# A change to a kernel

A Trainium2 kernel in raw Bass. Each change is traced through the code before it is run; then its result is given, and at the end why.

## The inputs

From the reference program:

~~~python
kernel_name = 'mk_decoder_preln_d4_seqx_r8_c445e1'
~~~

The reference program's inputs, by name, type and shape:

~~~text
x: float32 [32, 56, 128]
ctx_1024: float32 [32, 1500, 128]
mask_Bx1x1xS2_ff0: float32 [32, 1, 1, 1500]
L0_attn_key: float32 [2, 256, 128]
L0_attn_value: float32 [2, 256, 128]
L0_attn_in_proj_weight: float32 [384, 128]
L0_attn_out_proj_weight: float32 [128, 128]
L0_xattn_ln_m_w: float32 [128]
L0_xattn_ln_m_b: float32 [128]
L0_xattn_ln_l_w: float32 [128]
L0_xattn_ln_l_b: float32 [128]
L0_xattn_Wq: float32 [128, 512]
L0_xattn_Wkv: float32 [128, 1024]
L0_xattn_Wout: float32 [512, 128]
L0_ffn_Wr: float32 [8, 128]
L0_ffn_W1: float32 [8, 128, 512]
L0_ffn_b1: float32 [8, 512]
L0_ffn_Wo: float32 [512, 128]
L0_ffn_bo: float32 [128]
L0_ffn_gamma: float32 [128]
L0_ffn_beta: float32 [128]
L1_attn_time_maa_x: float32 [128]
L1_attn_time_maa_w: float32 [128]
L1_attn_time_maa_k: float32 [128]
L1_attn_time_maa_v: float32 [128]
L1_attn_time_maa_r: float32 [128]
L1_attn_time_maa_g: float32 [128]
L1_attn_time_maa_w1: float32 [128, 160]
L1_attn_time_maa_w2: float32 [5, 32, 128]
L1_attn_time_decay: float32 [128]
L1_attn_time_decay_w1: float32 [128, 64]
L1_attn_time_decay_w2: float32 [64, 128]
L1_attn_time_faaaa: float32 [2, 64]
L1_attn_Wr: float32 [128, 128]
L1_attn_Wk: float32 [128, 128]
L1_attn_Wv: float32 [128, 128]
L1_attn_Wg: float32 [128, 128]
L1_attn_Wo: float32 [128, 128]
L1_attn_ln_w: float32 [128]
L1_attn_ln_b: float32 [128]
L1_xattn_Wq: float32 [128, 128]
L1_xattn_bq: float32 [128]
L1_xattn_Wkv: float32 [128, 256]
L1_xattn_bkv: float32 [256]
L1_xattn_Wp: float32 [128, 128]
L1_xattn_bp: float32 [128]
L1_ffn_centroids: float32 [8, 128]
L1_ffn_ln_g: float32 [8, 128]
L1_ffn_ln_b: float32 [8, 128]
L1_ffn_w1: float32 [8, 128, 512]
L1_ffn_b1: float32 [8, 512]
L1_ffn_w2: float32 [8, 512, 128]
L1_ffn_b2: float32 [8, 128]
L2_attn_W_dt: float32 [128, 128]
L2_attn_b_dt: float32 [128]
L2_attn_W_B: float32 [16, 128]
L2_attn_W_C: float32 [16, 128]
L2_attn_A_log: float32 [128, 16]
L2_attn_D: float32 [128]
L2_xattn_w_cq: float32 [128]
L2_xattn_b_cq: float32 []
L2_xattn_w_c: float32 [128]
L2_xattn_b_c: float32 []
L2_xattn_w_q: float32 [128]
L2_xattn_b_q: float32 []
L2_xattn_W_l: float32 [128, 512]
L2_xattn_b_l: float32 [128]
L2_ffn_ln1_weight: float32 [128]
L2_ffn_ln1_bias: float32 [128]
L2_ffn_ln2_weight: float32 [128]
L2_ffn_ln2_bias: float32 [128]
L2_ffn_qkv_weight: float32 [192, 128]
L2_ffn_proj_weight: float32 [128, 128]
L2_ffn_router_weight: float32 [8, 128]
L2_ffn_moe_w1: float32 [8, 128, 256]
L2_ffn_moe_w2: float32 [8, 256, 128]
L3_attn_norm_scale: float32 [128]
L3_attn_wq: float32 [128, 16, 64]
L3_attn_wk: float32 [128, 16, 64]
L3_attn_wv: float32 [128, 16, 64]
L3_attn_w_out: float32 [16, 64, 128]
L3_attn_b_out: float32 [128]
L3_xattn_W: float32 [128, 256]
L3_xattn_b: float32 [128]
L3_ffn_w_gate: float32 [128, 16]
L3_ffn_w_noise: float32 [128, 16]
L3_ffn_W1: float32 [16, 128, 256]
L3_ffn_b1: float32 [16, 256]
L3_ffn_W2: float32 [16, 256, 128]
L3_ffn_b2: float32 [16, 128]
~~~

## The kernel

This version passes the check below. Parts that the changes do not touch are left out, as marked.

~~~python
from contextlib import ExitStack, contextmanager
import numpy as np
import concourse.bass as bass
from concourse import mybir
F32 = mybir.dt.float32
ALU = mybir.AluOpType
ACT = mybir.ActivationFunctionType
AX = mybir.AxisListType
BATCH, SEQ, D = 32, 56, 128
PAIRS = BATCH // 2
PT = 2 * SEQ
TOK = BATCH * SEQ
GROUP = 4
GT = GROUP * PT
CTX, TILES = 1500, 12
TP = CTX // TILES
BANKC = 4 * TP
# ... lines 18 to 24 left out
        def sb(label, shape):
            return es.enter_context(nc.sbuf_tensor(f"{name}_{label}", shape, F32))
# ... lines 27 to 31 left out
def bc(ap, shape):
    return ap.to_broadcast(shape)
# ... lines 34 to 38 left out
def normalise(nc, g, name, rounds, gain=None, shift=None):
    x, h_n, h_t, sq, ident, half = g["x"], g["h_n"], g["h_t"], g["sq"], g["ident"], g["half"]
    full = [PT, PAIRS, D]
    with stage(nc, name, "loaded summed mean centred squared sumsq var rstd normed turned copied") as (s, sb, ps):
        sums, mean, ssq, var, rstd = (sb(f"s{k}", [PT, PAIRS]) for k in range(5))
        aff = sb("affine", [D, 2])
        turn = ps("turn", [D, 4, 512])
        with nc.Block() as block:
# ... lines 47 to 53 left out
            def _(v):
                for k, (kind, eps) in enumerate(rounds):
# ... lines 56 to 64 left out
                        v.tensor_tensor(h_n[:], src[:], bc(mean[:, :, None], full), ALU.subtract).then_inc(s["centred"], 1)
# ... lines 66 to 69 left out
                    v.tensor_scalar(var[:], ssq[:], 1.0 / D, eps, ALU.mult, ALU.add).then_inc(s["var"], 1)
                    v.wait_ge(s["rstd"], n)
                    v.tensor_tensor(h_n[:], src[:], bc(rstd[:, :, None], full), ALU.mult).then_inc(s["normed"], 1)
            @block.gpsimd
            def _(pool):
                for k in range(len(rounds)):
                    pool.wait_ge(s["var"], k + 1)
                    pool.tensor_tensor(rstd[:], var[:], half[0:PT, 0:PAIRS], ALU.pow).then_inc(s["rstd"], 1)
            @block.scalar
            def _(act):
                centred = 0
                for k, (kind, eps) in enumerate(rounds):
                    if kind == "layer":
                        centred += 1
                        act.wait_ge(s["centred"], centred)
# ... lines 85 to 93 left out
                for b in range(4):
                    act.wait_ge(s["turned"], b + 1)
                    act.activation(h_t[:, b * GT:(b + 1) * GT], turn[:, b, 0:GT], ACT.Identity,
                                   scale=aff[:, 0:1] if gain is not None else 1.0,
                                   bias=aff[:, 1:2] if shift is not None else 0.0).then_inc(s["copied"], 1)
# ... lines 99 to 105 left out
HEADS = 16
# ... lines 107 to 118 left out
def softmax_vector(v, s, n, R, scores, mask, pr, mx, ls, rl):
# ... lines 120 to 124 left out
    v.tensor_reduce(mx, pr, AX.X, ALU.max).then_inc(s["rowmax"], 1)
    v.wait_ge(s["rowmax"], n)
    v.tensor_tensor(pr, pr, bc(mx[:, :, None], full), ALU.subtract).then_inc(s["shifted"], 1)
    v.wait_ge(s["probs"], n)
    v.tensor_reduce(ls, pr, AX.X, ALU.add).then_inc(s["rowsum"], 1)
    v.wait_ge(s["rowsum"], n)
    v.reciprocal(rl, ls).then_inc(s["inverse"], 1)
def turn_probs(pe, s, n, R, scores, pr, ident):
    pe.wait_ge(s["probs"], n)
    for h in range(HEADS):
        mm = pe.transpose(scores[0:R, h // 4, (h % 4) * R:(h % 4 + 1) * R], pr[:, h, :], ident[0:R, 0:R])
    mm.then_inc(s["turned"], 1)
def narrow_attention(nc, g, name, R, count, src, mask, scale, wqkv, wo_add, order=None):
    ident, h_t, x = g["ident"], g["h_t"], g["x"]
    last = "o_copied" if order else "done"
    names = ("loaded projected evacuated staged_q staged_k staged_h v_ready v_copied scores masked rowmax shifted "
             "probs rowsum inverse turned pt_act pt_vec pv o_ready o_turned o_copied out_ready done out2 added")
    with stage(nc, name, names) as (s, sb, ps):
# ... lines 143 to 145 left out
        pr = sb("pr", [R, HEADS, R]); pt = sb("pt", [R, HEADS, R]); on = sb("on", [R, D]); ot = sb("ot", [D, R])
        mx = sb("mx", [R, HEADS]); ls = sb("ls", [R, HEADS]); rl = sb("rl", [R, HEADS])
        o_t = sb("o_t", [D, TOK]) if order else None
        scores = ps("scores", [D, 4, 512]); pv = ps("pv", [D, 512]); mi = ps("mi", [D, 3, 512])
        with nc.Block() as block:
# ... lines 151 to 155 left out
            def _(pe):
# ... lines 157 to 164 left out
                with pe.Fori(0, count) as i:
# ... lines 166 to 176 left out
                    mm.then_inc(s["pv"], 1)
                    wait(pe, s, n, "o_ready")
                    pe.transpose(mi[:, 1, 0:R], on[:], ident[0:R, 0:R]).then_inc(s["o_turned"], 1)
# ... lines 180 to 182 left out
                if order:
                    pe.wait_ge(s["o_copied"], count)
                    for t in range(PAIRS):
# ... lines 186 to 189 left out
            def _(act):
                for b in range(8):
                    act.wait_ge(s["projected"], b + 1)
                    dst = (q_t if b < 4 else k_t)[:, (b % 4) * GT:(b % 4 + 1) * GT]
                    act.activation(dst, scores[:, b % 4, 0:GT], ACT.Copy, scale=scale if b < 4 else 1.0)\
# ... lines 195 to 197 left out
                with act.Fori(0, count) as i:
                    n = i + 1
                    act.wait_ge(s[last], i)
                    act.activation(src.fixed(hs), src.part(h_t, i), ACT.Copy).then_inc(s["staged_h"], 1)
                    act.activation(src.fixed(qs), src.part(q_t, i), ACT.Copy).then_inc(s["staged_q"], 1)
                    wait(act, s, n, "v_ready")
                    act.activation(vs[:], mi[0:R, 0, 0:D], ACT.Copy).then_inc(s["v_copied"], 1)
                    wait(act, s, n, "shifted")
                    act.activation(pr[:], pr[:], ACT.Exp).then_inc(s["probs"], 1)
                    wait(act, s, n, "turned")
                    act.activation(pt[:, 0:8, :].rearrange("k (a b) q -> k a (b q)", a=2), scores[0:R, 0:2, 0:4 * R], ACT.Copy)\
                        .then_inc(s["pt_act"], 1)
                    wait(act, s, n, "o_turned")
                    if order:
                        act.activation(order(o_t, i), mi[:, 1, 0:R].rearrange("d (b t) -> d b t", t=BATCH), ACT.Copy)\
                            .then_inc(s["o_copied"], 1)
                    else:
                        act.activation(ot[:], mi[:, 1, 0:R], ACT.Copy).then_inc(s["o_copied"], 1)
            @block.vector
            def _(v):
                v.wait_ge(s["evacuated"], 8)
                v.wait_ge(s["loaded"], 64)
                with v.Fori(0, count) as i:
                    n = i + 1
                    v.wait_ge(s[last], i)
                    v.tensor_tensor(src.heads(kb), src.all_heads(k_t, i), src.mask(hm), ALU.mult).then_inc(s["staged_k"], 1)
                    softmax_vector(v, s, n, R, scores, mk, pr[:], mx[:], ls[:], rl[:])
                    wait(v, s, n, "turned")
                    v.tensor_copy(pt[:, 8:16, :].rearrange("k (a b) q -> k a (b q)", a=2), scores[0:R, 2:4, 0:4 * R])\
                        .then_inc(s["pt_vec"], 1)
                    wait(v, s, n, "pv", "inverse")
                    v.tensor_tensor(on.rearrange("q (h e) -> q h e", h=HEADS), pv[0:R, 0:D].rearrange("q (h e) -> q h e", h=HEADS),
                                    bc(rl[:, :, None], [R, HEADS, 8]), ALU.mult).then_inc(s["o_ready"], 1)
# ... lines 231 to 237 left out
def l0_attention(nc, g, a):
    normalise(nc, g, "n0", [("layer", 1e-5)])
    narrow_attention(nc, g, "a0", PT, PAIRS, PairTokens, g["consts"]["causal_mask"], 8 ** -0.5,
                     a["L0_attn_in_proj_weight"], a["L0_attn_out_proj_weight"])
def rounds(eng, body):
    body(0)
    with eng.Fori(1, PAIRS - 1) as i:
        body(i)
    body(PAIRS - 1)
def l0_cross(nc, g, a):
    normalise(nc, g, "n1", [("layer", 1e-5), ("layer", 1e-5)], a["L0_xattn_ln_l_w"], a["L0_xattn_ln_l_b"])
    ident, ones, x, h_t, half = g["ident"], g["ones"], g["x"], g["h_t"], g["half"]
    QH, C, S = 8, 4, SEQ
    names = ("loaded negb heads heads_copied q_made q_act q_vec ctx0 ctx1 stats mv var rstd centred z_ready "
             "lat_ready q_ready turned freed0 freed1 scores max_ctx max_lat negmax probs sums inverse diag pl pv ol_copied mixed "
             "o_norm o_ready out_ready done")
    with stage(nc, "x0", names) as (s, sb, ps):
# ... lines 255 to 286 stand in the diff
                for dst, drm in ((wqt[:], a["L0_xattn_wq_t"]), (wkt[:], a["L0_xattn_wk_t"]), (wv[:], a["L0_xattn_wv"]), (wout[:], a["L0_xattn_wout"]),
                                 (ab[:, 0:1], a["L0_xattn_ln_m_w"]), (ab[:, 1:2], a["L0_xattn_ln_m_b"])):
                    sp.dma_start(dst, drm).then_inc(s["loaded"], 16)
                def body(i):
                    for j in range(2):
                        if not (isinstance(i, int) and i == 0):
                            sp.wait_ge(s["centred"], cnt(i, j, 1, -1))
                        sp.dma_start(cx[j][:], a["ctx"][bass.ds(i * 2 + j, 1), :, :, :].rearrange("o p t d -> (o p) t d")).then_inc(s[f"ctx{j}"], 16)
                rounds(sp, body)
            @block.tensor
            def _(pe):
                pe.wait_ge(s["loaded"], 96)
                for h in range(QH):
                    mm = pe.matmul(sc[:, h // 4, (h % 4) * D:(h % 4 + 1) * D], wqt[:, h, :], wkt[:, h, :], start=True, stop=True)
                mm.then_inc(s["heads"], 1)
                pe.wait_ge(s["heads_copied"], 1)
                for k in range(4 * QH):
                    if k >= 2:
                        pe.wait_ge(s["q_act" if k % 2 == 0 else "q_vec"], k // 2)
                    pe.matmul(sc[:, k % 2, 0:GT], mh[:, k // 4, :], h_t[:, (k % 4) * GT:(k % 4 + 1) * GT], start=True, stop=True)\
                        .then_inc(s["q_made"], 1)
# ... lines 308 to 332 stand in the diff
                    return mm
                def front(i, j, b):
                    def turn_context(bank):
                        for t in range(4):
                            mm = pe.transpose(bank[:, t * TP:(t + 1) * TP], z[j][:, 4 * b + t, :], ident[0:TP, 0:TP])
                        return mm
                    def latents(bank):
                        pe.transpose(bank[0:S, C * S:C * S + D], lt[j][:], ident[:])
                        for c in range(C):
                            mm = pe.matmul(bank[0:PT, c * S:(c + 1) * S], ql[j][:, 2 * c:2 * c + 2, :], lt[j][:], start=True, stop=True)
                        if j == 1 and not (isinstance(i, int) and i == 0):
                            mm = pair_out(i - 1, bank)
                        return mm
                    if b == 0:
                        pe.wait_ge(s["z_ready"], cnt(i, j, 1, 1))
                    if b < 3:
                        group(*front_group(i, j, b), turn_context)
                    else:
# ... lines 351 to 357 stand in the diff
                    elif not (isinstance(i, int) and i == 0 and j == 0):
                        if c == 0:
# ... lines 360 to 365 stand in the diff
                        if turned is not None and b < 2:
                            turned(b)
                    mm.then_inc(s["scores"], 1)
                def body(i):
                    for j in range(2):
                        first = isinstance(i, int) and i == 0 and j == 0
                        last = isinstance(i, int) and i == PAIRS - 1 and j == 1
                        before = (i, 0) if j else (i - 1, 1)
                        after = after_of(i, j)
# ... lines 375 to 433 stand in the diff
                act.wait_ge(s["heads"], 1)
                act.activation(mh.rearrange("k (a b) d -> k a (b d)", a=2), sc[:, 0:2, :], ACT.Copy, scale=64 ** -0.5).then_inc(s["heads_copied"], 1)
                for k in range(0, 4 * QH, 2):
                    act.wait_ge(s["q_made"], k + 1)
                    act.activation(q[:, k // 4, (k % 4) * GT:(k % 4 + 1) * GT], sc[:, 0, 0:GT], ACT.Copy).then_inc(s["q_act"], 1)
                act.wait_ge(s["q_act"], 2 * QH)
                act.wait_ge(s["q_vec"], 2 * QH)
                act.wait_ge(s["negb"], 1)
                def stage_queries(i, j):
                    cols = bass.ds((i * 2 + j) * S, S)
                    act.activation(lt[j][:], h_t[:, cols], ACT.Identity, bias=ab[:, 2:3]).then_inc(s["lat_ready"], 1)
                    act.activation(ql[j][:], q[:, :, cols], ACT.Copy)
                    act.activation(qz[j][:], q[:, :, cols], ACT.Identity, scale=ab[:, 0:1]).then_inc(s["q_ready"], 1)
                def shift_sums(i, j):
                    act.wait_ge(s["o_norm"], cnt(i, j, 1, 1))
                    act.activation(o1[:], o1[:], ACT.Identity, bias=ab[:, 1:2]).then_inc(s["o_ready"], 1)
                def exps(i, j, c):
# ... lines 451 to 468 stand in the diff
                    ins.then_inc(s["freed0"], 1)
                stage_queries(0, 0)
                front_copies(0, 0, 0)
                front_copies(0, 0, 2)
                exps(0, 0, 0)
                def body(i):
                    for j in range(2):
                        first = isinstance(i, int) and i == 0 and j == 0
# ... lines 477 to 520 stand in the diff
                v.wait_ge(s["loaded"], 96)
                v.tensor_scalar(ab[:, 2:3], ab[:, 1:2], -1.0, None, ALU.mult).then_inc(s["negb"], 1)
                for k in range(1, 4 * QH, 2):
                    v.wait_ge(s["q_made"], k + 1)
# ... lines 525 to 546 stand in the diff
                    v.tensor_tensor(x[:, i, :], turn[0:PT, bank, OUT:OUT + D], x[:, i, :], ALU.add).then_inc(s["done"], 1)
                def front_context(i, j):
                    group_ready(*front_group(i, j, 1))
                    v.tensor_copy(zt[:, BANKC:2 * BANKC], turn[:, 1, 0:BANKC]).then_inc(s["freed1"], 1)
                def front_latents(i, j):
                    group_ready(*front_group(i, j, 3))
# ... lines 553 to 561 stand in the diff
                    ins.then_inc(s["freed1"], 1)
                def maxima(i, j, c):
                    first = isinstance(i, int) and i == 0 and j == 0
                    v.wait_ge(s["scores"], cnt(i, j, C, c + 1))
                    if not (first and c < 2):
                        v.wait_ge(s["probs"], cnt(i, j, C, c - 1))
                    if not (first and c == 0):
                        v.wait_ge(s["negmax"], cnt(i, j, C, c))
# ... lines 570 to 581 stand in the diff
                def body(i):
                    for j in range(2):
                        first = isinstance(i, int) and i == 0 and j == 0
# ... lines 585 to 626 stand in the diff
ROUTE_STEPS = "r_logits r_max r_best r_order r_first r_picked "
def norm_vector(v, s, n, y, sq, st, size, eps):
    shape = list(y.shape)
    v.tensor_reduce(st[0], y, AX.X, ALU.add).then_inc(s["n_sum"], 1)
    wait(v, s, n, "n_sum")
    v.tensor_scalar(st[1], st[0], 1.0 / size, None, ALU.mult).then_inc(s["n_mean"], 1)
    wait(v, s, n, "n_mean")
    v.tensor_tensor(y, y, bc(st[1][:, :, None], shape), ALU.subtract).then_inc(s["n_centred"], 1)
# ... lines 635 to 637 left out
    v.tensor_reduce(st[2], sq, AX.X, ALU.add).then_inc(s["n_sumsq"], 1)
# ... lines 639 to 641 left out
    v.tensor_tensor(y, y, bc(st[4][:, :, None], shape), ALU.mult).then_inc(s["n_normed"], 1)
# ... lines 643 to 645 left out
def argmax_vector(v, s, n, p, value, top, rank, earlier, picked):
    shape = list(value.shape)
    v.tensor_reduce(top, value, AX.X, ALU.max).then_inc(s[p + "_max"], 1)
    wait(v, s, n, p + "_max")
    v.tensor_tensor(rank, value, bc(top[:, :, None], shape), ALU.is_equal).then_inc(s[p + "_best"], 1)
    wait(v, s, n, p + "_best")
    v.tensor_tensor(rank, rank, bc(earlier[0:shape[0], None, :], shape), ALU.mult).then_inc(s[p + "_order"], 1)
    wait(v, s, n, p + "_order")
    v.tensor_reduce(top, rank, AX.X, ALU.max).then_inc(s[p + "_first"], 1)
    wait(v, s, n, p + "_first")
    v.tensor_tensor(picked, rank, bc(top[:, :, None], shape), ALU.is_equal).then_inc(s[p + "_picked"], 1)
def l0_ffn(nc, g, a):
    normalise(nc, g, "n2", [("layer", 1e-5)])
    ident, x, h_n, h_t, C = g["ident"], g["x"], g["h_n"], g["h_t"], g["consts"]
    names = ("loaded staged picked_t mask_t spread masked inner gelu outer sum1 sum2 gained shifted done "
             + NORM_STEPS + ROUTE_STEPS)
    with stage(nc, "f0", names) as (s, sb, ps):
# ... lines 663 to 670 left out
        with nc.Block() as block:
# ... lines 672 to 679 left out
            def _(pe):
                pe.wait_ge(s["loaded"], 144)
                with pe.Fori(0, 4) as c:
# ... lines 683 to 688 left out
                    for t in range(GROUP):
                        mm = pe.transpose(spread[0:EXPERTS, 0, t * PT:(t + 1) * PT],
                                          oh[:, t, :], ident[0:PT, 0:PT])
# ... lines 692 to 709 left out
            def _(act):
                with act.Fori(0, 4) as c:
                    n = c + 1
                    act.wait_ge(s["done"], c)
                    act.activation(hs[:], h_t[:, bass.ts(c, GT)], ACT.Copy).then_inc(s["staged"], 1)
                    wait(act, s, n, "picked_t")
                    act.activation(oht[:], spread[0:EXPERTS, 0, 0:GT], ACT.Copy).then_inc(s["mask_t"], 1)
# ... lines 717 to 747 left out
def l1_attention(nc, g, a):
    normalise(nc, g, "n3", [("layer", 1e-5)])
    ident, x, h_t = g["ident"], g["x"], g["h_t"]
# ... lines 751 to 753 left out
    with stage(nc, "r1", names) as (s, sb, ps):
# ... lines 755 to 765 left out
        with nc.Block() as block:
# ... lines 767 to 775 left out
            def _(pe):
                pe.wait_ge(s["loaded"], 256)
                with pe.Fori(0, PAIRS) as i:
# ... lines 779 to 807 left out
                    pe.transpose(lo[:, 1, 0:PT], flat(y), ident[0:PT, 0:PT]).then_inc(s["y_turned"], 1)
# ... lines 809 to 834 left out
            def _(v):
# ... lines 836 to 839 left out
                with v.Fori(0, PAIRS) as i:
# ... lines 841 to 861 left out
                    for l, m in enumerate(HALVES):
                        shape = [D, 2, 64 // (2 * m), 2 * m]
# ... lines 864 to 895 left out
def l1_cross(nc, g, a):
    normalise(nc, g, "n4", [("layer", 1e-5)])
    ident, ones, x, h_t = g["ident"], g["ones"], g["x"], g["h_t"]
    C, S, KV = HEADS * SEQ // D, SEQ, 6
    TURNS = KV + 3 * C
# ... lines 901 to 903 left out
    with stage(nc, "x1", names) as (s, sb, ps):
# ... lines 905 to 907 left out
        pr = [sb(f"pr{k}", [D, CTX]) for k in range(3)]; pt = sb("pt", [TP, TILES, C * D])
        mx = sb("mx", [D, 2]); nm = sb("nm", [D, 2]); l = sb("l", [D, C]); rl = sb("rl", [D, C]); dg = sb("dg", [D, C * D])
        o1 = sb("o1", [D, 4, SEQ]); ub = sb("ub", [D, S]); ut = sb("ut", [D, PT]); acc = sb("acc", [PT, D])
        sc = ps("sc", [D, 6, 512]); turn = ps("turn", [D, 2, 512])
        oz, spread, out = sc[:, 3, :], sc[:, 4, :], sc[:, 5, :]
        def cnt(i, j, per, k):
            return i * (2 * per) + (j * per + k)
        with nc.Block() as block:
# ... lines 916 to 932 left out
            def _(pe):
# ... lines 934 to 937 left out
                def group(i, j, k, emit):
                    n = TURNS * j + k
                    if not (isinstance(i, int) and i == 0 and n < 2):
                        pe.wait_ge(s[f"freed{n % 2}"], i * TURNS + n // 2)
                    emit(turn[:, n % 2, :]).then_inc(s["turned"], 1)
                def copied(i, j, k):
                    n = TURNS * j + k
                    pe.wait_ge(s["freed0"], i * TURNS + (n + 1) // 2)
                    pe.wait_ge(s["freed1"], i * TURNS + n // 2)
# ... lines 947 to 949 left out
                def body(i):
                    for j in range(2):
                        first = isinstance(i, int) and i == 0 and j == 0
# ... lines 953 to 964 left out
                        def score(c, turned=None):
                            if c >= 2:
                                pe.wait_ge(s["masked"], cnt(i, j, C, c - 1))
                            elif c == 0 and not first:
                                pe.wait_ge(s["masked"], cnt(i, j, C, 0))
                            elif not first:
                                pe.wait_ge(s["oz_copied"], cnt(i, j, 1, 0))
                                pe.wait_ge(s["o_norm"], cnt(i, j, 1, 0))
                                if j == 0:
                                    pe.wait_ge(s["out_sum"], i)
                            for b in range(3):
                                mm = pe.matmul(sc[:, 3 * (c % 2) + b, 0:BANKC], qb[j].rearrange("d h t -> d (h t)")[:, c * D:(c + 1) * D],
                                               kt[:, b * BANKC:(b + 1) * BANKC], start=True, stop=True)
                                if turned is not None and b < 2:
                                    turn_group(turned, b)
                            mm.then_inc(s["scores"], 1)
                        def turn_group(c, b):
                            def tiles(bank):
                                for t in range(4):
                                    mm = pe.transpose(bank[0:TP, t * D:(t + 1) * D], pr[c % 3][:, (4 * b + t) * TP:(4 * b + t + 1) * TP], ident[:])
                                return mm
                            if b == 0:
                                pe.wait_ge(s["probs"], cnt(i, j, C, c + 1))
                            group(i, j, KV + 3 * c + b, tiles)
# ... lines 989 to 1013 left out
            def _(act):
# ... lines 1015 to 1018 left out
                def body(i):
                    for j in range(2):
                        first = isinstance(i, int) and i == 0 and j == 0
# ... lines 1022 to 1029 left out
                        def exps(c):
                            act.wait_ge(s["negmax"], cnt(i, j, C, c + 1))
                            if c == 0 and not first:
                                act.wait_ge(s["inverse"], cnt(i, j, 1, 0))
                            act.activation(pr[c % 3][:], pr[c % 3][:], ACT.Exp, bias=nm[:, c % 2:c % 2 + 1], accum_out=l[:, c:c + 1]).then_inc(s["probs"], 1)
# ... lines 1035 to 1058 left out
            def _(v):
# ... lines 1060 to 1066 left out
                def body(i):
                    for j in range(2):
                        first = isinstance(i, int) and i == 0 and j == 0
# ... lines 1070 to 1077 left out
                        def maxima(c):
                            v.wait_ge(s["scores"], cnt(i, j, C, c + 1))
                            if c == 0:
                                v.wait_ge(s[f"mask{j}"], i * 16 + 16)
                            if c >= 3:
                                v.wait_ge(s["turned"], cnt(i, j, TURNS, KV + 3 * (c - 2)))
                            elif not first:
                                v.wait_ge(s["turned"], cnt(i, j, TURNS, 0))
                            if not (first and c < 2):
                                v.wait_ge(s["probs"], cnt(i, j, C, c - 1))
                            apart(v)
                            v.tensor_tensor_reduce(pr[c % 3].rearrange("q (a b) -> q a b", a=3), sc[:, 3 * (c % 2):3 * (c % 2) + 3, 0:BANKC],
                                                   mk[j].rearrange("q (a b) -> q a b", a=3), 1.0, -3.0e38, ALU.add, ALU.max, mx[:, c % 2:c % 2 + 1])\
                                .then_inc(s["masked"], 1)
                            v.wait_ge(s["masked"], cnt(i, j, C, c + 1))
                            v.tensor_scalar(nm[:, c % 2:c % 2 + 1], mx[:, c % 2:c % 2 + 1], -1.0, None, ALU.mult).then_inc(s["negmax"], 1)
# ... lines 1094 to 1121 left out
def l1_ffn(nc, g, a):
    normalise(nc, g, "n5", [("layer", 1e-5)])
    ident, x, h_n, h_t, C = g["ident"], g["x"], g["h_n"], g["h_t"], g["consts"]
# ... lines 1125 to 1246 left out
def l2_attention(nc, g, a):
    normalise(nc, g, "n6", [("layer", 1e-5)])
    ident, x, h_t = g["ident"], g["x"], g["h_t"]
# ... lines 1250 to 1348 left out
def l2_cross(nc, g, a):
    normalise(nc, g, "n7", [("layer", 1e-5)])
    ident, ones, x, h_t, csum = g["ident"], g["ones"], g["x"], g["h_t"], g["ctx_sum"]
# ... lines 1352 to 1354 left out
    with stage(nc, "x2", names) as (s, sb, ps):
# ... lines 1356 to 1358 left out
        mx = sb("mx", [SEQ, 1]); nm = sb("nm", [SEQ, 1]); l = sb("l", [SEQ, 1]); il = sb("il", [SEQ, 1]); dg = sb("dg", [SEQ, SEQ])
        pvs = sb("pvs", [D, SEQ]); own = sb("own", [SEQ, 1]); row = sb("row", [1, SEQ]); r1 = sb("r1", [1, 4]); wc = sb("wc", [D, SEQ]); q2c = sb("q2c", [D, 1])
        acc = sb("acc", [PT, D])
        sc = ps("sc", [D, 3, 512]); turn = ps("turn", [D, 2, 512]); pv = ps("pv", [D, 512]); mi = ps("mi", [D, 512]); out = ps("out", [D, 512])
        with nc.Block() as block:
# ... lines 1364 to 1432 left out
            def _(v):
# ... lines 1434 to 1438 left out
                with v.Fori(0, PAIRS) as i:
                    for j in range(2):
# ... lines 1441 to 1469 left out
                        last = v.tensor_scalar(feat[:, 3, oc], feat[:, 0, oc], q2c[:, 0:1], None, ALU.mult)
# ... lines 1471 to 1476 left out
def l2_ffn(nc, g, a):
    ident, x, h_n, h_t, C = g["ident"], g["x"], g["h_n"], g["h_t"], g["consts"]
    with ExitStack() as es:
# ... lines 1480 to 1494 left out
        with stage(nc, "m2", names) as (s, sb, ps):
# ... lines 1496 to 1501 left out
            with nc.Block() as block:
# ... lines 1503 to 1547 left out
                def _(v):
                    v.wait_ge(s["loaded"], 64)
                    with v.Fori(0, 4) as c:
# ... lines 1551 to 1573 left out
                        for e in range(EXPERTS):
                            v.wait_ge(s["outer"], c * EXPERTS + (e + 1))
                            for t in range(GROUP):
                                part = outer[0:PT, e % 2, t * D:(t + 1) * D]
                                if e == 0:
                                    last = v.tensor_scalar(y[:, t, :], part, gt[:, t, e:e + 1], None, ALU.mult)
# ... lines 1580 to 1589 left out
def l3_attention(nc, g, a):
    normalise(nc, g, "n9", [("layer", 1e-5), ("rms", 1e-6)], a["L3_scale"])
    ident, x, h_t = g["ident"], g["x"], g["h_t"]
    names = ("loaded staged_h qk qk_copied v_ready v_copied scores masked rowmax shifted probs rowsum inverse turned "
             "pt_act pt_vec pv o_ready o_turned o_copied out_ready out_sum done")
    R, BLOCKS = PT, 8
# ... lines 1596 to 1598 left out
        pr = sb("pr", [R, HEADS, R]); pt = sb("pt", [R, HEADS, R]); on = sb("on", [R, 1024]); ot = sb("ot", [D, BLOCKS, R]); acc = sb("acc", [R, D])
        mx = sb("mx", [R, HEADS]); ls = sb("ls", [R, HEADS]); rl = sb("rl", [R, HEADS])
# ... lines 1601 to 1830 left out
def build(nc, a, out, consts, only=None):
    with ExitStack() as es:
        def sb(label, shape):
            return es.enter_context(nc.sbuf_tensor(label, shape, F32))
# ... lines 1835 to 1895 left out
~~~

## The check

Each version is built for the chip and then run in the instruction-level simulator with its race detector on. The run must end, and the outputs must be finite and agree with the reference within bounds. A version can fail by a data race, a semaphore race, a deadlock, NaN or inf, wrong values, a read of memory that it has not written, or a refusal by the build. The simulator fills memory that was never written with NaN and refuses most reads of bytes that still belong to an earlier tile.

## Change 1, to the kernel above

~~~diff
--- before.py
+++ after.py
@@ -255,32 +255,43 @@
         wqt = sb("wq_t", [64, QH, D]); wkt = sb("wk_t", [64, QH, D]); wv = sb("wv", [D, 512]); wout = sb("wout", [D, C, D])
         ab = sb("gain_shift", [D, 3]); mh = sb("heads", [D, QH, D]); q = sb("q", [D, QH, TOK])
         cx = [sb(f"ctx{j}", [TP, TILES, D]) for j in range(2)]; z = [sb(f"z{j}", [TP, TILES, D]) for j in range(2)]
-        bst = sb("bst", [TP, TILES, 6]); mv = sb("mv", [TP, TILES, 2]); rstd = sb("rstd", [TP, TILES, 1])
+        bst = sb("bst", [TP, TILES, 6]); mv = [sb(f"mv{j}", [TP, TILES, 2]) for j in range(2)]; rstd = sb("rstd", [TP, TILES, 1])
         zt = sb("z_t", [D, CTX]); lt = [sb(f"lat_t{j}", [D, S]) for j in range(2)]; ln = [sb(f"lat{j}", [S, D]) for j in range(2)]
         ql = [sb(f"q_lat{j}", [D, QH, S]) for j in range(2)]; qz = [sb(f"q_ctx{j}", [D, QH, S]) for j in range(2)]
-        pr = [sb(f"pr{k}", [PT, CTX + S]) for k in range(3)]; sl = sb("lat_scores", [PT, C, S]); pt = sb("pt", [TP, TILES, C * PT]); ptl = sb("ptl", [S, C * PT])
-        mx = sb("mx", [PT, 2]); nm = sb("nm", [PT, 2]); l = sb("l", [PT, C, 2]); ls = sb("ls", [PT, C]); rl = sb("rl", [PT, C])
+        pr = [sb(f"pr{k}", [PT, CTX + S]) for k in range(C)]; sl = [sb(f"lat_scores{j}", [PT, C, S]) for j in range(2)]; pt = sb("pt", [TP, TILES, C * PT]); ptl = sb("ptl", [S, C * PT])
+        mx = sb("mx", [PT, 2]); nm = sb("nm", [PT, 2]); l = [sb(f"l{j}", [PT, C, 2]) for j in range(2)]; ls = sb("ls", [PT, C]); rl = sb("rl", [PT, C])
         dg = sb("dg", [PT, C, PT]); ols = sb("ols", [D, C * PT]); o1 = sb("o1", [D, C * PT]); ut = sb("ut", [D, C, PT])
         sc = ps("sc", [D, 6, 512]); turn = ps("turn", [D, 2, 512])
         oz, ol, spread = (sc[:, b, :] for b in (3, 4, 5))
-        FRONT, CHUNKED = 4, 4 * C
-        TURNS = CHUNKED + FRONT + 2
+        FRONT = 4
+        TURNS = 4 * C + FRONT + 2
+        SHIFT = FRONT - 2
         OUT = C * S + D
         def cnt(i, j, per, k):
             return i * (2 * per) + (j * per + k)
+        def is_first(i, j):
+            return isinstance(i, int) and i == 0 and j == 0
+        def is_last(i, j):
+            return isinstance(i, int) and i == PAIRS - 1 and j == 1
+        def chunk_group(i, j, c, b):
+            if c == 0:
+                return (i, j, 2 + b if is_first(i, j) or b >= 2 else b)
+            return (i, j, 2 + 4 * c + b + (0 if c < 2 or is_last(i, j) else 2 if c == 2 else 4))
+        def front_group(i, j, b):
+            if is_first(i, j):
+                return (i, j, b - SHIFT)
+            return (*((i, 0) if j else (i - 1, 1)), (10, 11, 16, 17)[b])
+        def project_group(i, j, r):
+            return (i, j, 2 + 4 * C + r) if is_last(i, j) else (*after_of(i, j), 2 + r)
+        def after_of(i, j):
+            return (i, 1) if j == 0 else (i + 1, 0)
         def emitted(i, j, k):
-            return i * (2 * TURNS) + (FRONT + TURNS * j + k + 1)
+            return i * (2 * TURNS) + (SHIFT + TURNS * j + k + 1)
         def half_of(i, j, k):
-            n = FRONT + TURNS * j + k + 1
+            n = SHIFT + TURNS * j + k + 1
             return i * TURNS + (n + 1) // 2, i * TURNS + n // 2
-        def front_group(i, j, b):
-            if isinstance(i, int) and i == 0 and j == 0:
-                return 0, 0, b - FRONT
-            return (*((i, 0) if j else (i - 1, 1)), CHUNKED + b)
         def lat_scored(eng, i, j):
             eng.wait_ge(s["freed1"], half_of(*front_group(i, j, 3))[1])
-        def after_of(i, j):
-            return (i, 1) if j == 0 else (i + 1, 0)
         with nc.Block() as block:
             @block.sync
             def _(sp):
@@ -308,25 +319,21 @@
                 pe.wait_ge(s["q_act"], 2 * QH)
                 pe.wait_ge(s["q_vec"], 2 * QH)
                 def group(i, j, k, emit):
-                    bank = (FRONT + k) % 2
-                    if not (isinstance(i, int) and i == 0 and j == 0 and FRONT + k < 2):
+                    bank = (SHIFT + k) % 2
+                    if not (is_first(i, j) and SHIFT + k < 2):
                         pe.wait_ge(s[f"freed{bank}"], half_of(i, j, k - 2)[bank])
                     apart(pe)
                     emit(turn[:, bank, :]).then_inc(s["turned"], 1)
                 def copied(i, j, k):
-                    evens, odds = half_of(i, j, k)
-                    pe.wait_ge(s["freed0"], evens)
-                    pe.wait_ge(s["freed1"], odds)
-                def copied_one(i, j, k):
-                    bank = (FRONT + k) % 2
+                    bank = (SHIFT + k) % 2
                     pe.wait_ge(s[f"freed{bank}"], half_of(i, j, k)[bank])
-                def project(i, j, k, r):
+                def project(i, j, r):
                     def half_heads(bank):
                         for c in range(2 * r, 2 * r + 2):
                             mm = pe.matmul(bank[:, (c % 2) * PT:(c % 2 + 1) * PT], wv[:, c * D:(c + 1) * D], o1[:, c * PT:(c + 1) * PT], start=True, stop=True)
                         return mm
                     pe.wait_ge(s["o_ready"], cnt(i, j, 1, 1))
-                    group(i, j, k + r, half_heads)
+                    group(*project_group(i, j, r), half_heads)
                 def pair_out(i, bank):
                     for c in range(C):
                         mm = pe.matmul(bank[0:PT, OUT:OUT + D], ut[:, c, :], wout[:, c, :], start=(c == 0), stop=(c == C - 1))
@@ -351,7 +358,6 @@
                         pe.wait_ge(s["lat_ready"], cnt(i, j, 1, 1))
                         pe.wait_ge(s["q_ready"], cnt(i, j, 1, 1))
                         group(*front_group(i, j, 3), latents)
-                        copied(*front_group(i, j, 2))
                 def score(i, j, c, turned=None):
                     if c >= 2:
                         pe.wait_ge(s["probs"], cnt(i, j, C, c - 1))
@@ -360,6 +366,9 @@
                             pe.wait_ge(s["probs"], cnt(i, j, C, -1))
                         else:
                             pe.wait_ge(s["o_norm"], cnt(i, j, 1, 0))
+                    if c == 0:
+                        for b in (1, 2):
+                            copied(*front_group(i, j, b))
                     for b in range(3):
                         mm = pe.matmul(sc[0:PT, 3 * (c % 2) + b, 0:BANKC], qz[j][:, 2 * c:2 * c + 2, :], zt[:, b * BANKC:(b + 1) * BANKC],
                                        start=True, stop=True)
@@ -375,59 +384,62 @@
                         def turn_group(c, b):
                             def tiles(bank):
                                 if b == 3:
-                                    return pe.transpose(bank[0:S, 0:PT], pr[c % 3][:, CTX:CTX + S], ident[0:PT, 0:PT])
+                                    return pe.transpose(bank[0:S, 0:PT], pr[c][:, CTX:CTX + S], ident[0:PT, 0:PT])
                                 for t in range(4):
-                                    mm = pe.transpose(bank[0:TP, t * PT:(t + 1) * PT], pr[c % 3][:, (4 * b + t) * TP:(4 * b + t + 1) * TP], ident[0:PT, 0:PT])
+                                    mm = pe.transpose(bank[0:TP, t * PT:(t + 1) * PT], pr[c][:, (4 * b + t) * TP:(4 * b + t + 1) * TP], ident[0:PT, 0:PT])
                                 return mm
                             if b == 0:
                                 pe.wait_ge(s["probs"], cnt(i, j, C, c + 1))
-                            group(i, j, 4 * c + b, tiles)
+                            group(*chunk_group(i, j, c, b), tiles)
                         def sums(b, tiles):
                             if tiles[0] % 4 == 0:
-                                copied_one(i, j, 4 * (C - 1) + b)
+                                copied(*chunk_group(i, j, C - 1, b))
                             for t in tiles:
                                 mm = pe.matmul(oz[:, 0:C * PT], z[j][:, t, :], pt[:, t, :], start=(t == 0), stop=(t == TILES - 1))
                             return mm
-                        score(i, j, 1, None if first else lambda b: project(*before, TURNS - 2, b))
-                        turn_group(0, 0)
-                        turn_group(0, 1)
+                        def later(b):
+                            if not last:
+                                front(*after, b)
+                        if not first:
+                            turn_group(0, 0)
+                            turn_group(0, 1)
+                        score(i, j, 1, None if first else lambda b: project(*before, b))
+                        if first:
+                            turn_group(0, 0)
+                            turn_group(0, 1)
                         score(i, j, 2, lambda b: turn_group(0, 2 + b))
                         turn_group(1, 0)
                         turn_group(1, 1)
                         score(i, j, 3, lambda b: turn_group(1, 2 + b))
+                        later(0)
+                        later(1)
                         for b in range(4):
                             turn_group(2, b)
+                        later(2)
+                        later(3)
+                        if not last:
+                            score(*after, 0)
                         turn_group(3, 0)
                         turn_group(3, 1)
                         sums(0, (0, 1))
                         turn_group(3, 2)
                         sums(0, (2, 3))
                         turn_group(3, 3)
-                        sums(1, (4, 5))
-                        if not last:
-                            front(*after, 0)
-                        sums(1, (6, 7))
-                        if not last:
-                            front(*after, 1)
-                        sums(2, (8, 9))
-                        copied_one(i, j, 4 * C - 1)
+                        sums(1, (4, 5, 6, 7))
+                        copied(*chunk_group(i, j, C - 1, 3))
                         pe.matmul(ol[:, 0:C * PT], ln[j][:], ptl[:], start=True, stop=True).then_inc(s["pl"], 1)
-                        if not last:
-                            front(*after, 2)
                         pe.wait_ge(s["diag"], cnt(i, j, 1, 1))
                         pe.matmul(spread[:, 0:C * PT], ones[0:PT, :], dg[:], start=True, stop=True)
-                        mm = sums(2, (10, 11))
+                        mm = sums(2, (8, 9, 10, 11))
                         mm.then_inc(s["pv"], 1)
-                        if not last:
-                            front(*after, 3)
-                            score(*after, 0)
                 for b in range(FRONT):
                     front(0, 0, b)
                 score(0, 0, 0)
                 rounds(pe, body)
                 for r in range(2):
-                    project(PAIRS - 1, 1, CHUNKED, r)
-                copied(PAIRS - 1, 1, CHUNKED + 1)
+                    project(PAIRS - 1, 1, r)
+                for r in range(2):
+                    copied(*project_group(PAIRS - 1, 1, r))
                 pair_out(PAIRS - 1, turn[:, 0, :]).then_inc(s["out_ready"], 1)
             @block.scalar
             def _(act):
@@ -451,18 +463,16 @@
                     act.wait_ge(s["negmax"], cnt(i, j, C, c + 1))
                     if c == 0:
                         lat_scored(act, i, j)
-                        if not (isinstance(i, int) and i == 0 and j == 0):
-                            act.wait_ge(s["sums"], cnt(i, j, 1, 0))
-                    act.activation(pr[c % 3][:, CTX:CTX + S], sl[:, c, :], ACT.Exp, bias=nm[:, c % 2:c % 2 + 1], accum_out=l[:, c, 1:2])
-                    act.activation(pr[c % 3][:, 0:CTX].rearrange("q (a b) -> q a b", a=3), sc[0:PT, 3 * (c % 2):3 * (c % 2) + 3, 0:BANKC], ACT.Exp,
-                                   bias=nm[:, c % 2:c % 2 + 1], accum_out=l[:, c, 0:1]).then_inc(s["probs"], 1)
+                    act.activation(pr[c][:, CTX:CTX + S], sl[j][:, c, :], ACT.Exp, bias=nm[:, c % 2:c % 2 + 1], accum_out=l[j][:, c, 1:2])
+                    act.activation(pr[c][:, 0:CTX].rearrange("q (a b) -> q a b", a=3), sc[0:PT, 3 * (c % 2):3 * (c % 2) + 3, 0:BANKC], ACT.Exp,
+                                   bias=nm[:, c % 2:c % 2 + 1], accum_out=l[j][:, c, 0:1]).then_inc(s["probs"], 1)
                 def group_ready(i, j, k):
                     act.wait_ge(s["turned"], emitted(i, j, k))
                 def front_copies(i, j, b):
                     group_ready(*front_group(i, j, b))
                     act.activation(zt[:, b * BANKC:(b + 1) * BANKC], turn[:, 0, 0:BANKC], ACT.Copy).then_inc(s["freed0"], 1)
-                def copy_heads(i, j, k):
-                    group_ready(i, j, k)
+                def copy_heads(i, j):
+                    group_ready(*project_group(i, j, 0))
                     for e in range(2):
                         ins = act.activation(ut[64 * e:64 * e + 64, 0:2, j * S:(j + 1) * S],
                                              turn[64 * e:64 * e + 64, 0, 0:2 * PT].rearrange("d (c t) -> d c t", c=2)[:, :, e * S:(e + 1) * S], ACT.Copy)
@@ -477,44 +487,53 @@
                         last = isinstance(i, int) and i == PAIRS - 1 and j == 1
                         before = (i, 0) if j else (i - 1, 1)
                         after = after_of(i, j)
-                        def copies(c):
-                            for b in (0, 2):
-                                group_ready(i, j, 4 * c + b)
-                                act.activation(pt[:, 4 * b:4 * b + 4, c * PT:(c + 1) * PT], turn[0:TP, 0, 0:4 * PT].rearrange("p (t q) -> p t q", t=4),
-                                               ACT.Copy).then_inc(s["freed0"], 1)
+                        def copy(c, b):
+                            group_ready(*chunk_group(i, j, c, b))
+                            act.activation(pt[:, 4 * b:4 * b + 4, c * PT:(c + 1) * PT], turn[0:TP, 0, 0:4 * PT].rearrange("p (t q) -> p t q", t=4),
+                                           ACT.Copy).then_inc(s["freed0"], 1)
+                        copy(0, 0)
                         exps(i, j, 1)
                         if not first:
-                            copy_heads(*before, TURNS - 2)
-                        copies(0)
+                            copy_heads(*before)
+                        copy(0, 2)
+                        copy(1, 0)
                         exps(i, j, 2)
-                        copies(1)
-                        exps(i, j, 3)
+                        copy(1, 2)
                         if not last:
                             stage_queries(*after)
-                        copies(2)
-                        copies(3)
+                            front_copies(*after, 0)
+                        copy(2, 0)
+                        exps(i, j, 3)
+                        copy(2, 2)
                         if not last:
-                            front_copies(*after, 0)
+                            front_copies(*after, 2)
+                        copy(3, 0)
+                        if not last:
+                            exps(*after, 0)
+                        copy(3, 2)
                         act.wait_ge(s["pl"], cnt(i, j, 1, 1))
                         act.activation(ols[:], ol[:, 0:C * PT], ACT.Copy).then_inc(s["ol_copied"], 1)
-                        if not last:
-                            front_copies(*after, 2)
                         shift_sums(i, j)
-                        if not last:
-                            exps(*after, 0)
                 rounds(act, body)
-                copy_heads(PAIRS - 1, 1, CHUNKED)
+                copy_heads(PAIRS - 1, 1)
             @block.gpsimd
             def _(pool):
+                shape = [TP, TILES, D]
                 def body(i):
                     for j in range(2):
                         pool.wait_ge(s["mv"], cnt(i, j, 1, 1))
-                        if not (isinstance(i, int) and i == 0 and j == 0):
+                        if not is_first(i, j):
                             pool.wait_ge(s["z_ready"], cnt(i, j, 1, 0))
                         apart(pool)
-                        pool.tensor_scalar(rstd[:], mv[:, :, 1:2], 1e-5, None, ALU.add).then_inc(s["var"], 1)
+                        pool.tensor_scalar(rstd[:], mv[j][:, :, 1:2], 1e-5, None, ALU.add).then_inc(s["var"], 1)
                         pool.wait_ge(s["var"], cnt(i, j, 1, 1))
                         pool.tensor_tensor(rstd[:], rstd[:], half[0:TP, 0:TILES].rearrange("p (t o) -> p t o", o=1), ALU.pow).then_inc(s["rstd"], 1)
+                        if not (isinstance(i, int) and i == 0):
+                            pool.wait_ge(s["pv"], cnt(i, j, 1, -1))
+                        pool.tensor_tensor(z[j][:], cx[j][:], bc(mv[j][:, :, 0:1], shape), ALU.subtract).then_inc(s["centred"], 1)
+                        pool.wait_ge(s["centred"], cnt(i, j, 1, 1))
+                        pool.wait_ge(s["rstd"], cnt(i, j, 1, 1))
+                        pool.tensor_tensor(z[j][:], z[j][:], bc(rstd[:], shape), ALU.mult).then_inc(s["z_ready"], 1)
                 rounds(pool, body)
             @block.vector
             def _(v):
@@ -525,22 +544,17 @@
                     v.tensor_copy(q[:, k // 4, (k % 4) * GT:(k % 4 + 1) * GT], sc[:, 1, 0:GT]).then_inc(s["q_vec"], 1)
                 def statistics(i, j):
                     v.wait_ge(s[f"ctx{j}"], i * 16 + 16)
+                    if not is_first(i, j):
+                        v.wait_ge(s["mv"], cnt(i, j, 1, 0))
+                    if not (isinstance(i, int) and i == 0):
+                        v.wait_ge(s["z_ready"], cnt(i, j, 1, -1))
                     for t in range(TILES):
                         v.bn_stats(bst[:, t, :], cx[j][:, t, :]).then_inc(s["stats"], 1)
                     v.wait_ge(s["stats"], cnt(i, j, TILES, TILES))
                     apart(v)
                     for t in range(TILES):
-                        ins = v.bn_aggr(mv[:, t, :], bst[:, t, :])
+                        ins = v.bn_aggr(mv[j][:, t, :], bst[:, t, :])
                     ins.then_inc(s["mv"], 1)
-                def norm_context(i, j):
-                    shape = [TP, TILES, D]
-                    v.wait_ge(s["mv"], cnt(i, j, 1, 1))
-                    if not (isinstance(i, int) and i == 0):
-                        v.wait_ge(s["pv"], cnt(i, j, 1, -1))
-                    v.tensor_tensor(z[j][:], cx[j][:], bc(mv[:, :, 0:1], shape), ALU.subtract).then_inc(s["centred"], 1)
-                    v.wait_ge(s["centred"], cnt(i, j, 1, 1))
-                    v.wait_ge(s["rstd"], cnt(i, j, 1, 1))
-                    v.tensor_tensor(z[j][:], z[j][:], bc(rstd[:], shape), ALU.mult).then_inc(s["z_ready"], 1)
                 def group_ready(i, j, k):
                     v.wait_ge(s["turned"], emitted(i, j, k))
                 def add_out(i, bank):
@@ -553,9 +567,9 @@
                     if j == 1 and not (isinstance(i, int) and i == 0):
                         add_out(i - 1, 1)
                     v.tensor_copy(ln[j][:], turn[0:S, 1, C * S:C * S + D])
-                    v.tensor_copy(sl[:], turn[0:PT, 1, 0:C * S].rearrange("q (c t) -> q c t", c=C)).then_inc(s["freed1"], 1)
-                def copy_heads(i, j, k):
-                    group_ready(i, j, k)
+                    v.tensor_copy(sl[j][:], turn[0:PT, 1, 0:C * S].rearrange("q (c t) -> q c t", c=C)).then_inc(s["freed1"], 1)
+                def copy_heads(i, j):
+                    group_ready(*project_group(i, j, 1))
                     for e in range(2):
                         ins = v.tensor_copy(ut[64 * e:64 * e + 64, 2:4, j * S:(j + 1) * S],
                                             turn[64 * e:64 * e + 64, 1, 0:2 * PT].rearrange("d (c t) -> d c t", c=2)[:, :, e * S:(e + 1) * S])
@@ -570,12 +584,12 @@
                     v.tensor_reduce(mx[:, 0:1], sc[0:PT, 3 * (c % 2):3 * (c % 2) + 3, 0:BANKC], AX.XY, ALU.max).then_inc(s["max_ctx"], 1)
                     if c == 0:
                         lat_scored(v, i, j)
-                    v.tensor_reduce(mx[:, 1:2], sl[:, c, :], AX.X, ALU.max).then_inc(s["max_lat"], 1)
+                    v.tensor_reduce(mx[:, 1:2], sl[j][:, c, :], AX.X, ALU.max).then_inc(s["max_lat"], 1)
                     v.wait_ge(s["max_ctx"], cnt(i, j, C, c + 1))
                     v.wait_ge(s["max_lat"], cnt(i, j, C, c + 1))
                     v.tensor_reduce(nm[:, c % 2:c % 2 + 1], mx[:], AX.X, ALU.max, negate=True).then_inc(s["negmax"], 1)
                 statistics(0, 0)
-                norm_context(0, 0)
+                statistics(0, 1)
                 front_context(0, 0)
                 front_latents(0, 0)
                 maxima(0, 0, 0)
@@ -585,42 +599,45 @@
                         last = isinstance(i, int) and i == PAIRS - 1 and j == 1
                         before = (i, 0) if j else (i - 1, 1)
                         after = after_of(i, j)
-                        def copies(c):
-                            group_ready(i, j, 4 * c + 1)
+                        def copy_context(c):
+                            group_ready(*chunk_group(i, j, c, 1))
                             v.tensor_copy(pt[:, 4:8, c * PT:(c + 1) * PT], turn[0:TP, 1, 0:4 * PT].rearrange("p (t q) -> p t q", t=4)).then_inc(s["freed1"], 1)
-                            group_ready(i, j, 4 * c + 3)
+                        def copy_latents(c):
+                            group_ready(*chunk_group(i, j, c, 3))
                             v.tensor_copy(ptl[:, c * PT:(c + 1) * PT], turn[0:S, 1, 0:PT]).then_inc(s["freed1"], 1)
+                        copy_context(0)
                         maxima(i, j, 1)
                         if not first:
-                            copy_heads(*before, TURNS - 1)
-                        copies(0)
+                            copy_heads(*before)
+                        copy_latents(0)
                         maxima(i, j, 2)
-                        if not last:
-                            statistics(*after)
-                        copies(1)
+                        copy_context(1)
+                        copy_latents(1)
                         maxima(i, j, 3)
                         if not last:
-                            norm_context(*after)
-                        copies(2)
-                        copies(3)
+                            front_context(*after)
+                        copy_context(2)
+                        copy_latents(2)
+                        if not last:
+                            front_latents(*after)
+                            maxima(*after, 0)
+                        copy_context(3)
+                        copy_latents(3)
                         v.wait_ge(s["probs"], cnt(i, j, C, C))
-                        v.tensor_reduce(ls[:], l[:], AX.X, ALU.add).then_inc(s["sums"], 1)
+                        v.tensor_reduce(ls[:], l[j][:], AX.X, ALU.add).then_inc(s["sums"], 1)
                         v.wait_ge(s["sums"], cnt(i, j, 1, 1))
                         v.reciprocal(rl[:], ls[:]).then_inc(s["inverse"], 1)
                         v.wait_ge(s["inverse"], cnt(i, j, 1, 1))
                         v.tensor_tensor(dg[:], bc(ident[0:PT, None, 0:PT], [PT, C, PT]), bc(rl[:, :, None], [PT, C, PT]), ALU.mult).then_inc(s["diag"], 1)
-                        if not last:
-                            front_context(*after)
+                        if not last and not is_last(*after):
+                            statistics(*after_of(*after))
                         v.wait_ge(s["ol_copied"], cnt(i, j, 1, 1))
                         v.wait_ge(s["pv"], cnt(i, j, 1, 1))
                         v.scalar_tensor_tensor(o1[:], oz[:, 0:C * PT], ab[:, 0:1], ols[:], ALU.mult, ALU.add).then_inc(s["mixed"], 1)
                         v.wait_ge(s["mixed"], cnt(i, j, 1, 1))
                         v.tensor_tensor(o1[:], o1[:], spread[:, 0:C * PT], ALU.mult).then_inc(s["o_norm"], 1)
-                        if not last:
-                            front_latents(*after)
-                            maxima(*after, 0)
                 rounds(v, body)
-                copy_heads(PAIRS - 1, 1, CHUNKED + 1)
+                copy_heads(PAIRS - 1, 1)
                 v.wait_ge(s["out_ready"], 1)
                 add_out(PAIRS - 1, 0)
 NORM_STEPS = "n_sum n_mean n_centred n_squared n_sumsq n_var n_rstd n_normed "
~~~

### Trace

1. The hunks, in order.
- Allocations: `mv`, `sl`, `l` become pairs and `pr` goes from 3 to 4. Group indices become `chunk_group`, `front_group`, `project_group`, with `SHIFT` = 2 and `TURNS` = 22.
- PE helpers: `group`, `copied`, `project`; `copied` leaves `front` and `score` gains two at c == 0.
- PE body: reordered, with the next round's `front` and `score(*after, 0)` moved earlier.
- ACT: `exps` loses its `sums` wait; copies reordered.
- Pool takes the context normalisation.
- DVE: `statistics` gains two waits and runs two rounds ahead; copies and `maxima(*after, 0)` reordered.

2. Do the new group numbers equal PE's emission order? Middle round: chunk 0 b0,b1 = 0,1; project = 2,3; chunk 0 b2,b3 = 4,5; chunk 1 = 6..9; front 0,1 = 10,11; chunk 2 = 12..15; front 2,3 = 16,17; chunk 3 = 18..21. That is 22 groups. First round: fronts -2..1, chunk 0 = 2..5 with no project, then the same. Last round (15,1): 0..9, chunk 2 = 10..13, chunk 3 = 14..17, then project 18,19. Every index is met in order.

3. Do the counts fit? `emitted(0,0,-2)` = 1. `half_of(0,0,-2)` has n = 1, giving freed0 1, freed1 0. At (i,0,k=0), the wait on k-2 = -2 is freed0 ≥ 22i+1, the count after 44i+1 groups. Bank is k % 2, and all ACT groups are even, all DVE groups odd.

4. Do the consumers increment in that order? ACT: 0, 2 (heads), 4, 6, 8, 10, 12, 14, 16, 18, 20. DVE: 1, 3 (heads), 5, 7, 9, 11, 13, 15, 17, 19, 21. Both rise by two, so no `freed` value can be reached by a wrong copy.

5. Deadlock, middle round. `score(1)` waits for `o_norm` of the round before, which DVE produces at its body's end. Its project groups 2,3 need freed 0,1: `copy(0, 0)` and `copy_context(0)` stand before `exps 1` and `maxima 1`. Group 8 needs copy 6, which precedes `exps 2`. Group 9 needs copy 7, after `maxima 2`, whose scores are complete by then. Group 16 needs copy 14, after `exps 3`; scores 3 precede it on PE. `score(*after, 0)` needs probs of chunk 2 and copies 11 and 16, all reachable. Group 21 needs copy 19, after `maxima(*after, 0)`, whose scores were issued before group 18.

6. First round: `score(1)` precedes `turn_group(0,0)`, while ACT and DVE begin with copies of groups 2,3. PE does not wait on chunk 1's probs before issuing those, and chunk 0's probs come from the preamble's `exps(0, 0, 0)`. The last round omits fronts, and groups 18,19 have their final `copy_heads`. No cycle appears.

7. `zt`: is it overwritten while score 3 reads it? Front group 10 is issued after `score(i, j, 3, ...)`. The Trainium skill's tensor-engine page states that matmuls start and complete in program order, so `turned` for 10 implies score 3 has finished. Reading: `copied(*front_group(i, j, b))` for b = 1, 2 gives freed1 through 11 and freed0 through 16, which includes 10. All three thirds are covered, although `front` no longer waits.

8. PSUM banks 0..2: the early score waits `cnt(i, j, C, -1)`, meaning chunks 0,1,2 of the current round have been exponentiated; chunk 2 used those banks. Banks 3..5: `sums`, `ol` and `spread` come after `turn_group(3,0)`, which waits on four probs, so exps 3 has read them. Next `score(1)` waits `o_norm`, and `o_norm` follows `ol_copied` and the reads of `oz` and `spread`.

9. `pr`: `exps(*after, 0)` writes `pr[0]` while chunk 3 is still being turned from `pr[3]`. With three buffers those would be the same slot; with `pr[c]` they differ. Chunk 0's transposes precede the score that gates that exp.

10. The `sums` wait removed from `exps`: `l[j]` of round r is rewritten in r+2. That exp waits `negmax`, and DVE issued it after waiting `sums` of r and r+1. Closed. `sl[j]` is likewise rewritten only two rounds on, after its exps. `nm[:, 0:1]` for the next round waits on chunk 2's probs.

11. `pt` and `ptl`: the next round's chunk 0 turn is issued after `sums(2, (8, 9, 10, 11))`, so its copies cannot overtake those reads. Before each quarter is read, `copied(*chunk_group(i, j, C - 1, b))` covers that bank's copies of every chunk.

12. Pool normalisation. Removed from DVE: waits on `mv`, `pv`, `centred`, `rstd`; each reappears on Pool. `z[j]` is rewritten after pv ≥ R-1, so rounds through R-2 have finished. `rstd` is rewritten only after z_ready ≥ R. All operands are SBUF; a `tensor_tensor` with a broadcast is legal there without touching PSUM.

13. `statistics` for R: mv ≥ R and z_ready ≥ R-1, so round R-2's use of `mv[j]` is finished. The `ctx` load for R waits centred ≥ R-1, i.e. R-2 centred; bn_stats of R-2 precede its `mv`. Rounds: 2 up front plus bodies 0..29 make 32. DVE's wait in body r for R = r+2 needs Pool's round r only, already used by PE. `apart` is left out, so whether the three waits before `bn_stats` would need it cannot be read; the old norm code also waited twice without it.

14. `ut`: `pair_out(i - 1, bank)` sits in group 17 of body (i,0). Group 16 waited freed0 through 14 and group 17 freed1 through 15, which include heads 2 and 3. The next writes to `ut` follow projects issued after `pair_out`. Last pair: both `copied(*project_group(...))` precede `pair_out` into bank 0, and `add_out(PAIRS - 1, 0)` waits `out_ready`.

15. Space grows by 6224 + 896 + 96 + 32 = 7248 bytes. The stage's printed tensors come to 170,748 bytes per partition; the global list is left out, so the total cannot be formed. About 42 KB remains under the 208 KiB figure; `x`, `h_n`, `h_t` and `sq` plausibly take about 31 KB of it.

16. Weighing: no fault is established. The riskiest new access is `score(*after, 0)` reading `zt` and writing banks 0..2 while chunk 3 is pending; `copied` for b = 1, 2 and the probs wait close it. Residual risk lies in space and the unseen `apart`. The forecast is a pass.

Verdict before the run: it passes the check (chance of passing: 85 in 100).

### Result

The version passed the check.

## Why change 1 passed

A near version failed with a data race:

~~~text
RaceCondition: Single-core race (core 0)
WRITE(x0_bst) without proper synchronization with prior op READ(x0_bst) which is DVE instruction #194, but this WRITE is only synchronized with DVE instructions through #193.
Prior Instruction I-2197 : DVE BNStatsAggregate out=[dt.float32@x0_mv0_set:[[24, 125], [1, 2]]] in=[dt.float32@x0_bst_set:[[72, 125], [1, 6]]] 
Current Instruction I-2210 : DVE BNStats wait:S[x0_ctx1]>=16 out=[dt.float32@x0_bst_set:[[72, 125], [1, 6]]] in=[dt.float32@x0_ctx1_set:[[1536, 125], [1, 128]]]  update:S[x0_stats]++1
~~~

From that version to this one:

~~~diff
--- before.py
+++ after.py
@@ -545,4 +545,6 @@
                 def statistics(i, j):
                     v.wait_ge(s[f"ctx{j}"], i * 16 + 16)
+                    if not is_first(i, j):
+                        v.wait_ge(s["mv"], cnt(i, j, 1, 0))
                     if not (isinstance(i, int) and i == 0):
                         v.wait_ge(s["z_ready"], cnt(i, j, 1, -1))
~~~

`bst` stays one buffer for all rounds while `mv` becomes a pair. `statistics` now runs for two rounds back to back on the Vector engine: `statistics(0, 0)`, then `statistics(0, 1)`. The second call's `bn_stats` rewrites `bst` just after the first call's `bn_aggr` read it.

The removed `norm_context` held this order in the passing kernel: Vector's `v.wait_ge(s["mv"], cnt(i, j, 1, 1))` came before the next `statistics`. Pool waits on `mv`, as it did before, for its own reads, and that holds nothing on Vector between these two calls. The new line does: `v.wait_ge(s["mv"], cnt(i, j, 1, 0))`. For round (0, 1) it asks for `mv` at 1, which only the last `bn_aggr` of round (0, 0) raises; for round R it asks for R.

The near version differs by these two lines alone. Its message names the pair: the read of `x0_bst` by I-2197, a `BNStatsAggregate` into `x0_mv0`, and the write by I-2210, a `BNStats` that waits only for `x0_ctx1`. Vector was synchronised through #193 and the read is #194.

The rule, that this write must be synchronised with the earlier read even on one engine, comes from the message. The Trainium skill's Vector engine page measures a same-engine read-after-write as unsafe without a semaphore; it does not settle this write-after-read on the chip, which is not run.

The trace in hindsight. The forecast was right. The trace closed the ring order and the moved reads, but it never named `bst`, the place where the near version broke. Step 13 came closest: it quoted "mv ≥ R" and used it only for `mv[j]`.

Step 10 is false in "after waiting `sums` of r and r+1". `maxima(*after, 0)` stands before the `sums` wait in body r+1, so only `sums` of r has been waited for; that is enough, since `l[j]` belongs to r.

Step 12 is false in "each reappears on Pool". Pool's `mv` wait stood there before and cannot hold Vector between `statistics(0, 0)` and `statistics(0, 1)`; Vector's replacement is in `statistics`.

The pass settles step 15's space doubt, which rested on the left-out global list, and, for the simulator, step 13's unseen `apart`.

To carry over. When a block moves from one engine to another, list what each of its waits also ordered for the buffers left behind on the old engine. A scratch buffer kept single while its result is doubled needs a wait or an explicit drain between the last read and the next write, even on one engine.
